# A change to a kernel

A Trainium2 kernel in raw Bass. Each change is traced through the code before it is run; then its result is given, and at the end why.

## The inputs

From the reference program:

~~~python
kernel_name = 'mk_gnn_resnorm_d2_gnn_r16_cf1a6d'
~~~

The reference program's inputs, by name, type and shape:

~~~text
x: float32 [6250, 128]
src: int32 [200000]
dst: int32 [200000]
edge_type_8: int32 [200000]
node_type_4: int32 [6250]
L0_gnn_W: float32 [128, 256]
L0_gnn_b: float32 [128]
L1_gnn_W_Q: float32 [4, 128, 128]
L1_gnn_W_K: float32 [4, 128, 128]
L1_gnn_W_V: float32 [4, 128, 128]
L1_gnn_W_edge: float32 [8, 128, 128]
L1_gnn_mu: float32 [8]
~~~

## The kernel

This version passes the check below. Parts that the changes do not touch are left out, as marked.

~~~python
from collections import namedtuple
from contextlib import ExitStack
import concourse.bass as bass
from concourse import mybir
ALU = mybir.AluOpType
ACT = mybir.ActivationFunctionType
AX = mybir.AxisListType.X
F32 = mybir.dt.float32
BF16 = mybir.dt.bfloat16
I32 = mybir.dt.int32
U32 = mybir.dt.uint32
P = 128
RUN = 8
HALF = P * RUN
BLOCK = 2 * HALF
# ... lines 16 to 22 stand in the diff
SUM_EPS = 1e-10
Pair = namedtuple("Pair", "it b v turn here")
Block = namedtuple("Block", "it b u turn here")
Tile = namedtuple("Tile", "n t k turn")
Group = namedtuple("Group", "n g k turn")
def gnn_kernel(nc, x, src, dst, etype, ntype, w0, b0, wq, wk, wv, we, mu, out):
    N, D = x.shape
    E = src.shape[0]
    NT = wq.shape[0]
    ET = we.shape[0]
    assert D == P and NT * D == 512 and ET * D == 1024
    TILES = -(-N // P)
    LAST = N - (TILES - 1) * P
    NPAD = TILES * P
    GROUPS = NPAD // WIN
    LAST_GROUP = N - (GROUPS - 1) * WIN
    NBLK = -(-E // BLOCK)
    NHALF = 2 * NBLK
    EDGE_COLS = NHALF * RUN
# ... lines 42 to 48 stand in the diff
    with ExitStack() as ctx:
        def sb(name, shape, dt=F32):
            return ctx.enter_context(nc.sbuf_tensor(name, shape, dt))
        def sem(name):
            return ctx.enter_context(nc.semaphore(name))
# ... lines 54 to 64 stand in the diff
        stage = sb("stage", [P, 4, COLS], U32)
        keysT = sb("keysT", [P, 4, 512])
        probT = sb("probT", [P, HALF])
        prob = sb("prob", [P, RUN, P])
        away = sb("away", [P, COLS, WIN], BF16)
        identf = sb("identf", [P, P])
# ... lines 71 to 77 stand in the diff
        first = sb("first", [P, NHALF])
        base_f = sb("base_f", [P, NHALF])
        base_i = sb("base_i", [1, NHALF], I32)
        plan = sb("plan", [P, 4])
        passes_i = sb("passes_i", [1, 2], I32)
        cols = sb("cols", [P, 4])
        spread = sb("spread", [P, 2, P])
        larger = sb("larger", [P, WIN])
        delta = sb("delta", [P, 2, 2, WIN])
        factor = sb("factor", [P, 2, 2, WIN])
        scaled = sb("scaled", [P, 2, 2, WIN])
# ... lines 89 to 92 left out
        stats = sb("stats", [P, 6])
        aggr = sb("aggr", [P, 2])
        rstd = sb("rstd", [P, 1])
        eps_col = sb("eps_col", [P, 1])
# ... lines 97 to 103 left out
        kv_ring = [ring[:, u * COLS * 2 * D:(u + 1) * COLS * 2 * D].rearrange("p (j c) -> p j c", c=2 * D)
                   for u in range(SLOTS1)]
        def parts(tile, at, end):
            def part(n):
# ... lines 108 to 126 left out
        attnT, attn_inverse = (idx_part(WIN) for _ in range(2))
        y_sum = idx_part(D)[0:WIN, :]
        x1_group = [idx_part(D)[0:WIN, :] for _ in range(SLOTS1)]
        y_group = [idx_part(D)[0:WIN, :] for _ in range(SLOTS1)]
        pairs = [ctx.enter_context(nc.psum_tensor(f"banks{i}", [P, 2, 512], F32)) for i in range(4)]
        bank = [pairs[i // 2][:, i % 2, :] for i in range(8)]
        pair = [b[:, :, :].rearrange("p a b -> p (a b)") for b in pairs]
        part = [bank[6][:, 0:2 * WIN], bank[7][:, P:P + 2 * WIN]]
        maxima = bank[7][:, 0:P]
# ... lines 136 to 138 left out
        consts_ready = sem("consts_ready")
# ... lines 140 to 152 left out
        l0_rows = [sem(f"l0_rows{u}") for u in range(2 * SLOTS0)]
        l0_free = [sem(f"l0_free{u}") for u in range(SLOTS0)]
# ... lines 155 to 169 left out
        x1_stored = [sem(f"x1_stored{k}") for k in range(2)]
        typed_ready = sem("typed_ready")
        typedT_ps = sem("typedT_ps")
        typedT_ready = sem("typedT_ready")
# ... lines 174 to 179 stand in the diff
        kw_low = sem("kw_low")
        kw_high = sem("kw_high")
        row_stored = [sem(f"row_stored{k}") for k in range(2)]
        l1_start = sem("l1_start")
# ... lines 184 to 193 stand in the diff
        max_ready = sem("max_ready")
        prob_ready = sem("prob_ready")
        probT_ps = sem("probT_ps")
        prob_copied = sem("prob_copied")
        spread_ready = sem("spread_ready")
        rep_ps = sem("rep_ps")
        part_ps = sem("part_ps")
# ... lines 201 to 214 stand in the diff
        def gate(e, s, value):
            e.wait_ge(s, value)
            e.sem_inc(gates_passed, 1)
        def passes(e):
            e.wait_ge(passes_ready, 1)
            return e.value_load(passes_i[0:1, 0:1], min_val=1, max_val=NPASS)
        PAIRS = [-(-(TILES - v) // 2) for v in range(2)]
        TURNS = [-(-(NBLK - u) // SLOTS1) for u in range(SLOTS1)]
        def first_sweep(e, ps_, body, end):
            def pair_(i, v, half):
                return Pair(ps_ * NBLK + i * 2, i * 2, v, ps_ * PAIRS[v] + half, half)
            def tile(t, k, half):
                return Tile(ps_ * TILES + t, t, k, ps_ * PAIRS[k] + half)
            body(pair_(0, 0, 0), None)
            with e.Fori(0, (TILES - 1) // 2) as q:
                body(pair_(q * 2 + 1, 1, q), tile(q * 2, 0, q))
                body(pair_(q * 2 + 2, 0, q + 1), tile(q * 2 + 1, 1, q))
            end(tile(TILES - 1, 0, TILES // 2))
# ... lines 233 to 252 stand in the diff
            e.dma_start(tile[:, 0:FULL * RUN].rearrange("p (h j) -> p h j", j=RUN),
                        dram[0:FULL * HALF].rearrange("(h p j) -> p h j", p=P, j=RUN)).then_inc(s, 16)
            e.dma_start(tile[0:REST // RUN, FULL * RUN:EDGE_COLS],
                        dram[FULL * HALF:E].rearrange("(p j) -> p j", j=RUN)).then_inc(s, 16)
        @block.sync
        def _(sp):
            sp.wait_ge(pads_ready, 3)
            load_edges(sp, dst_i, dst, L["dst"])
            load_edges(sp, src_idx[:, 0:EDGE_COLS].bitcast(I32), src, L["src"])
            sp.wait_ge(L["src"], 32)
            load_edges(sp, etype_i, etype, L["etype"])
            for w_s, w in ((wq_s, wq), (wk_s, wk), (wv_s, wv), (we_s, we)):
                sp.dma_start(w_s, w.rearrange("t i o -> i t o")).then_inc(L["weights"], 16)
# ... lines 266 to 271 stand in the diff
            def store(tile):
                gate(sp, x1_ready, tile.n + 1)
                sp.dma_start(x1_dram[bass.ds(tile.t * P, P), :], x1_tile[tile.k]).then_inc(x1_stored[tile.k], 16)
                gate(sp, kw_low, tile.n + 1)
# ... lines 276 to 281 stand in the diff
                    for k in range(2):
                        load_x(q * 2 + k + 1, 1 - k)
                        store(Tile(ps_ * TILES + q * 2 + k, q * 2 + k, k, None))
                for t in range(TILES - 3, TILES):
                    if t + 1 < TILES:
                        load_x(t + 1, (t + 1) % 2, P if t + 2 < TILES else LAST)
                    store(Tile(ps_ * TILES + t, t, t % 2, None))
# ... lines 289 to 295 stand in the diff
                gate(sp, y_ready, group.n + 1)
                sp.dma_start(out[bass.ds(group.g * WIN, rows), :], y_group[group.k][0:rows, :]
                             ).then_inc(y_stored[group.k], 16)
# ... lines 299 to 312 stand in the diff
        def _(pool):
            tail = slice(FULL * RUN, EDGE_COLS)
            pool.memset(dst_i[:, tail], -4096).then_inc(pads_ready, 1)
            pool.memset(src_idx[:, FULL * RUN:], 0).then_inc(pads_ready, 1)
            pool.memset(etype_i[:, tail], 0).then_inc(pads_ready, 1)
            pool.iota(iota_i[:, :], pattern=[[1, WIN]], base=0, channel_multiplier=0).then_inc(consts_ready, 1)
            pool.iota(bound_i[:, :], pattern=[[WIN, NBLK], [0, 2]], base=-WIN, channel_multiplier=0
                      ).then_inc(consts_ready, 1)
            pool.memset(identf[:, :], 0.0).then_inc(pool_step, 1)
            pool.wait_ge(pool_step, 1)
            pool.affine_select(out=identf[:, :], in_=identf[:, :], compare_op=ALU.not_equal, fill=1.0, base=0,
                               pattern=[[-1, P]], channel_multiplier=1).then_inc(consts_ready, 1)
            pool.memset(onesf[:, :], 1.0).then_inc(consts_ready, 1)
# ... lines 326 to 332 stand in the diff
                           ).then_inc(L["small"], 16)
            pool.dma_start(bias_c[:, :], b0.rearrange("(d a) -> d a", a=1)).then_inc(L["small"], 16)
            pool.dma_start(mu_b[:, :], mu.rearrange("(a d) -> a d", a=1).broadcast_to([P, ET])).then_inc(L["small"], 16)
            count = passes(pool)
            def gather(rows, table_, j, u, s):
                pool.indirect_dma_start(rows[u][:, j, :], None, table_,
                                        bass.IndirectOffsetOnAxis(ap=stage[:, u, j:j + 1], axis=0)).then_inc(s, 16)
            def l0(ps_, i, u):
                gate(pool, l0_idx, ps_ * (TILES + 1) + i * 2 + u // 2 + 1)
                gate(pool, l0_free[u], ps_ * PAIRS[u // 2] + i + 1)
# ... lines 343 to 351 stand in the diff
                                                    (SLOTS1, l1, l1_rows, l1_taken, l1_reset)):
                pool.sem_inc(reset, 1)
                with pool.Fori(0, count) as ps_:
                    with pool.Fori(0, NBLK // slots) as i:
                        for u in range(slots):
                            body(ps_, i, u)
                    for u in range(NBLK % slots):
                        body(ps_, NBLK // slots, u)
                    gate(pool, taken, ps_ + 1)
                    pool.inc_swdge_sem(rows, [16 * RUN * -(-(NBLK - k // 2) // slots) for k in range(2 * slots)],
                                       mode="sub")
                    pool.sem_inc(reset, 1)
                if body is l0:
                    pool.wait_ge(l1_start, 1)
        @block.tensor
        def _(pe):
            pe.wait_ge(consts_ready, 8)
            pe.wait_ge(L["w0"], 16)
            pe.transpose(bank[2][:, 0:P], w0_s[:, 0:D], identf[:, :])
            pe.transpose(bank[2][:, P:2 * P], w0_s[:, D:2 * D], identf[:, :]).then_inc(w0_ps, 1)
# ... lines 372 to 376 left out
            pe.matmul(bank[1][:, 0:1], onesf[:, :], plan[:, 0:1], start=True, stop=True).then_inc(inside_ps, 1)
            pe.wait_ge(w0_ready, 1)
            pe.wait_ge(L["weights"], 64)
            count = passes(pe)
            def sum_block(pair_, o):
                u = 2 * pair_.v + o
                pe.wait_ge(hot_ready, pair_.it + o + 1)
                for h in range(2):
                    pe.wait_ge(l0_rows[2 * u + h], (pair_.here + 1) * (16 * RUN))
                    for what in range(2):
                        at = (h * 2 + what) * WIN
                        for j in range(RUN):
                            mm = pe.matmul(bank[o][:, at:at + WIN],
# ... lines 390 to 392 left out
                mm.then_inc(l0_part, 1)
            def transpose_x(tile):
                pe.wait_ge(x_loaded[tile.k], (tile.turn + 1) * 16)
                pe.transpose(bank[2][:, 0:P], x_tile[tile.k], identf[:, :]).then_inc(xT_ps, 1)
            def first_product(tile):
# ... lines 398 to 400 left out
                pe.matmul(bank[2][:, 0:P], w0T[:, 1, :], meanT, start=False, stop=True).then_inc(reluT_ps, 1)
            def transpose_relu(tile):
                pe.wait_ge(relu_ready, tile.n + 1)
                pe.transpose(bank[2][:, 0:P], reluT, identf[:, :]).then_inc(relu_ps, 1)
            def transpose_typed(tile):
                pe.wait_ge(typed_ready, tile.n + 1)
                for t in range(NT):
                    tr = pe.transpose(bank[3][:, t * P:(t + 1) * P], x1_typed[:, t, :], identf[:, :])
                tr.then_inc(typedT_ps, 1)
            def project_keys(tile):
                pe.wait_ge(typedT_ready, tile.n + 1)
                for t in range(NT):
                    mm = pe.matmul(bank[4][:, 0:P], wk_s[:, t, :], x1_typedT[:, t, :], start=(t == 0), stop=(t == NT - 1))
                mm.then_inc(k_ps, 1)
                for t in range(NT):
                    mm = pe.matmul(bank[6][:, 0:P], x1_typedT[:, t, :], wv_s[:, t, :], start=(t == 0), stop=(t == NT - 1))
                mm.then_inc(v_ps, 1)
            def project_queries(tile):
                for t in range(NT):
                    mm = pe.matmul(bank[5][:, 0:P], wq_s[:, t, :], x1_typedT[:, t, :], start=(t == 0), stop=(t == NT - 1))
                mm.then_inc(q_ps, 1)
            def edge_keys(tile):
                pe.wait_ge(kT_ready, tile.n + 1)
                pe.matmul(bank[7], kT, we_s[:, 0:4, :], start=True, stop=True)
                pe.matmul(bank[3], kT, we_s[:, 4:8, :], start=True, stop=True).then_inc(kw_ps, 1)
# ... lines 426 to 440 left out
                tile_products(tile)
                project_queries(tile)
            with pe.Fori(0, count) as ps_:
                gate(pe, l0_reset, ps_ + 1)
# ... lines 445 to 450 stand in the diff
                    for q in range(2):
                        for j in range(4):
                            at = q * 512 + j * P
                            mm = pe.matmul(scores[h * WIN:(h + 1) * WIN, at:at + P], away[:, h * RUN + q * 4 + j, :],
# ... lines 455 to 465 stand in the diff
                pe.wait_ge(l1_rows[2 * new.u + h], (new.here + 1) * (16 * RUN))
                for g in range(2 * h, 2 * h + 2):
                    if g >= 2:
                        pe.wait_ge(keysT_ready, new.it * 4 + g - 1)
                    for j in range(4):
                        tr = pe.transpose(bank[g % 2][:, j * P:(j + 1) * P], kv_ring[new.u][:, g * 4 + j, 0:D],
                                          identf[:, :])
# ... lines 473 to 512 stand in the diff
                pe.sem_inc(l1_taken, 1)
        @block.scalar
        def _(act):
            act.dma_start(w0_s, w0[:, :]).then_inc(L["w0"], 16)
            act.wait_ge(w0_ps, 1)
            act.activation(w0T[:, :, :], by_type(bank[2][:, 0:2 * P]), ACT.Copy).then_inc(w0_ready, 1)
            act.wait_ge(L["small"], 64)
            act.wait_ge(L["src"], 32)
            count = passes(act)
            def copy_x(tile):
                act.wait_ge(xT_ps, tile.n + 1)
                act.activation(xT, bank[2][:, 0:P], ACT.Copy).then_inc(xT_copied, 1)
            def relu(tile):
                act.wait_ge(reluT_ps, tile.n + 1)
                act.activation(reluT, bank[2][:, 0:P], ACT.Relu, bias=bias_c[:, 0:1]).then_inc(relu_ready, 1)
            def deviation(tile):
                act.wait_ge(var_ready, tile.n + 1)
                act.activation(rstd[:, :], aggr[:, 1:2], ACT.Sqrt, bias=eps_col[:, 0:1]).then_inc(std_ready, 1)
            def copy_typed(tile):
                act.wait_ge(typedT_ps, tile.n + 1)
                act.activation(x1_typedT, by_type(bank[3]), ACT.Copy).then_inc(typedT_ready, 1)
            def copy_projected(tile):
                act.wait_ge(k_ps, tile.n + 1)
                act.activation(kT, bank[4][:, 0:P], ACT.Copy).then_inc(kT_ready, 1)
                act.wait_ge(row_stored[tile.k], (tile.turn + 1) * 16)
                act.wait_ge(v_ps, tile.n + 1)
                act.activation(kv_rows[tile.k][:, :, D:2 * D], bank[6][:, 0:P].unsqueeze(1).broadcast_to([P, ET, D]),
# ... lines 540 to 546 stand in the diff
            def stage_pair(v, b):
                act.activation(stage[:, 2 * v:2 * v + 2, :].bitcast(I32).rearrange("p a b -> p (a b)"),
                               src_idx[:, bass.ds(b * COLS, 2 * COLS)].bitcast(I32), ACT.Copy).then_inc(l0_idx, 1)
# ... lines 550 to 557 left out
            def next_pair(pair_):
                if not isinstance(pair_.b, int) or pair_.b > 0:
                    gate(act, l0_part, pair_.it)
# ... lines 561 to 565 left out
            with act.Fori(0, count) as ps_:
# ... lines 567 to 569 left out
            def stage_block(u, b):
                act.activation(stage[:, u, :].bitcast(I32), key_idx[:, bass.ds(b * COLS, COLS)].bitcast(I32), ACT.Copy
                               ).then_inc(l1_idx, 1)
            def copy_keys(new, h):
# ... lines 574 to 602 stand in the diff
            steps = [0]
            def setup(ins):
                steps[0] += 1
                ins.then_inc(setup_vec, 1)
                dve.wait_ge(setup_vec, steps[0])
            edges = lambda t: t.rearrange("p (h j) -> p h j", j=RUN)
            over = lambda t: t[:, :].unsqueeze(2).broadcast_to([P, NHALF, RUN])
            dve.wait_ge(L["dst"], 32)
            setup(dve.tensor_copy(dst_f[:, :], dst_i))
            dve.sem_inc(dst_ready, 1)
            dve.wait_ge(consts_ready, 8)
            dve.tensor_copy(iota_f[:, :], iota_i[:, :])
            dve.tensor_scalar(negid[:, :], identf[:, :], NEG, None, ALU.mult)
            dve.memset(plan[:, 3:4], 0.0)
            dve.wait_ge(first_ps, 1)
            setup(dve.tensor_copy(first[:, :], bank[0][:, 0:NHALF]))
            test, low = ring[:, 0:EDGE_COLS], base_f
# ... lines 620 to 625 left out
            dve.sem_inc(inside_ready, 1)
# ... lines 627 to 630 left out
            dve.sem_inc(passes_ready, 1)
            for u in range(SLOTS0):
                dve.sem_inc(l0_free[u], 1)
            count = passes(dve)
# ... lines 635 to 646 left out
            for e in range(ET):
                ins = dve.tensor_scalar(we_s[:, e, :], we_s[:, e, :], mu_b[:, e:e + 1], SCALE, ALU.mult, ALU.mult)
            setup(ins)
            dve.sem_inc(keys_ready, 1)
            dve.sem_inc(l0_added, 1)
            def tables(chain, ps_):
                dve.scalar_tensor_tensor(base_f[:, :], first[:, :], plan[:, 1:2],
                                         plan[:, 3:4].broadcast_to([P, NHALF]), ALU.mult, ALU.add).then_inc(chain, 1)
# ... lines 655 to 663 left out
            def bases(b):
                return [dve.value_load(base_i[0:1, bass.ds(b * 2 + h, 1)], min_val=0, max_val=NPAD) for h in range(2)]
# ... lines 666 to 668 left out
            def add_block(pair_, o):
                base = bases(pair_.b + o)
                dve.wait_ge(l0_part, pair_.it + o + 1)
                dve.sem_inc(l0_free[2 * pair_.v + o], 1)
                for h in range(2):
                    dve.wait_ge(l0_added, (pair_.it + o) * 2 + h + 1)
                    win = sums[:, :, bass.ds(base[h], WIN)]
                    dve.tensor_tensor(win, bank[o][:, h * 2 * WIN:(h + 1) * 2 * WIN].rearrange("p (a w) -> p a w", w=WIN),
                                      win, ALU.add).then_inc(l0_added, 1)
            def mean(tile, added):
                w = bass.ds(tile.t * P, P)
                def link(ins, k):
                    ins.then_inc(tile_vec, 1)
                    dve.wait_ge(tile_vec, tile.n * 6 + k)
# ... lines 683 to 688 left out
                dve.tensor_tensor(meanT, summed, alone, ALU.add).then_inc(mean_ready, 1)
            def norm_x1(tile):
                def link(ins, k):
                    ins.then_inc(tile_vec, 1)
                    dve.wait_ge(tile_vec, tile.n * 6 + k)
                dve.wait_ge(relu_ps, tile.n + 1)
                link(dve.tensor_tensor(summed, bank[2][:, 0:P], x_tile[tile.k], ALU.add), 4)
                dve.bn_stats(stats[:, :], summed).then_inc(tile_vec, 1)
                gate(dve, tile_vec, tile.n * 6 + 5)
                dve.bn_aggr(aggr[:, :], stats[:, :]).then_inc(var_ready, 1)
                dve.wait_ge(std_ready, tile.n + 1)
                link(dve.reciprocal(rstd[:, :], rstd[:, :]), 6)
                dve.wait_ge(x1_stored[tile.k], (tile.turn + 1) * 16)
# ... lines 702 to 704 left out
                for t in range(NT):
                    m = ntype_m[:, bass.ds(tile.t, 1), t:t + 1].rearrange("p a b -> p (a b)")
                    ins = dve.tensor_scalar(x1_typed[:, t, :], x1_tile[tile.k], m, None, ALU.mult)
                ins.then_inc(typed_ready, 1)
            def copy_rows(tile):
                dve.wait_ge(kw_ps, tile.n + 1)
                dve.wait_ge(row_stored[tile.k], (tile.turn + 1) * 16)
                dve.tensor_copy(kv_rows[tile.k][:, 0:4, 0:D], by_type(bank[7])).then_inc(kw_low, 1)
            with dve.Fori(0, count) as ps_:
                tables(l0_tables, ps_)
                def l0(pair_, tile):
# ... lines 716 to 718 left out
                    if tile:
                        finish_tile(tile, pair_.it * 2 + 3)
                    add_block(pair_, 1)
                def finish_tile(tile, added):
                    mean(tile, added)
                    norm_x1(tile)
                    copy_rows(tile)
# ... lines 726 to 739 stand in the diff
                group_link(group, dve.reciprocal(attn_inverse, attn_inverse), 2)
                dve.tensor_tensor(attnT, sums[:, 0, win], attn_inverse, ALU.mult).then_inc(attn_ready, 1)
            def finish(group):
# ... lines 743 to 820 stand in the diff
            setup(dve.memset(negmax[:, :], -FLOOR))
            with dve.Fori(0, count) as ps_:
                tables(l1_tables, ps_)
                second_sweep(dve, ps_, l1)
_INS = ["x", "src", "dst", "edge_type_8", "node_type_4", "L0_gnn_W", "L0_gnn_b", "L1_gnn_W_Q", "L1_gnn_W_K",
        "L1_gnn_W_V", "L1_gnn_W_edge", "L1_gnn_mu"]
def kernel(**inputs):
# ... lines 828 to 833 left out
    for name in _INS:
        a = _np.ascontiguousarray(inputs[name])
        arrays[f"in_{name}_dram"] = a
        args.append(nc.dram_tensor(f"in_{name}_dram", a.shape, _mybir.dt.from_np(a.dtype), kind="ExternalInput").ap())
# ... lines 838 to 841 left out
~~~

## The check

Each version is built for the chip and then run in the instruction-level simulator with its race detector on. The run must end, and the outputs must be finite and agree with the reference within bounds. A version can fail by a data race, a semaphore race, a deadlock, NaN or inf, wrong values, a read of memory that it has not written, or a refusal by the build. The simulator fills memory that was never written with NaN and refuses most reads of bytes that still belong to an earlier tile.

## Change 1, to the kernel above

~~~diff
--- before.py
+++ after.py
@@ -16,7 +16,9 @@
 COLS = 2 * RUN
 WIN = 64
 SLOTS0 = 4
-SLOTS1 = 3
+SLOTS1 = 4
+AHEAD = SLOTS1 - 1
+SUM_LINKS = 4
 NEG = -1.0e30
 FLOOR = -1.0e9
 LN_EPS = 1e-5
@@ -42,7 +44,7 @@
     FULL = E // HALF
     REST = E - FULL * HALF
     assert FULL == NHALF - 1 and REST % RUN == 0 and REST > 0
-    assert NBLK == GROUPS and LAST_GROUP > 0 and NBLK % 4 == 2 and NBLK % SLOTS1 == 2
+    assert NBLK == GROUPS and LAST_GROUP > 0 and NBLK % SLOTS0 == 2 and NBLK % SLOTS1 == 2
     NPASS = NPAD // WIN + 1
     NACC = NPAD + WIN
     SCALE = float(D) ** -0.5
@@ -54,11 +56,12 @@
         table = nc.dram_tensor("kv_table", (NPAD * ET, 2 * D), F32, kind="Internal").ap()
         table_rows = table.rearrange("(n e) c -> n (e c)", e=ET)
         x1_dram = nc.dram_tensor("x1_rows", (NPAD, D), F32, kind="Internal").ap()
+        q_dram = nc.dram_tensor("queries_t", (D, NACC), F32, kind="Internal").ap()
         sums = sb("sums", [P, 2, NACC])
         negmax = sb("negmax", [P, NACC])
-        queries_all = sb("queries_all", [P, NACC])
+        q_tile = sb("q_tile", [P, 2, P])
         src_idx = sb("src_idx", [P, EDGE_COLS + 2 * COLS], U32)
-        key_idx = sb("key_idx", [P, EDGE_COLS + 2 * COLS], U32)
+        key_idx = sb("key_idx", [P, EDGE_COLS + AHEAD * COLS], U32)
         dst_f = sb("dst_f", [P, EDGE_COLS])
         rel = sb("rel", [P, EDGE_COLS])
         ring = sb("ring", [P, SLOTS1 * COLS * 2 * D])
@@ -71,7 +74,7 @@
         negid = sb("negid", [P, P], BF16)
         onesf = sb("onesf", [P, P])
         onesb = sb("onesb", [P, P], BF16)
-        queries = sb("queries", [P, 2, WIN])
+        queries = sb("queries", [P, SLOTS1, 2, WIN])
         iota_i = sb("iota_i", [P, WIN], I32)
         iota_f = sb("iota_f", [P, WIN])
         bound_i = sb("bound_i", [P, NHALF], I32)
@@ -174,6 +177,8 @@
         k_ps = sem("k_ps")
         q_ps = sem("q_ps")
         q_copied = sem("q_copied")
+        q_stored = [sem(f"q_stored{k}") for k in range(2)]
+        q_pad = sem("q_pad")
         v_ps = sem("v_ps")
         kT_ready = sem("kT_ready")
         kw_ps = sem("kw_ps")
@@ -184,10 +189,9 @@
         l1_tables = sem("l1_tables")
         l1_idx = sem("l1_idx")
         l1_rows = [sem(f"l1_rows{u}") for u in range(2 * SLOTS1)]
-        l1_free = [sem(f"l1_free{u}") for u in range(2 * SLOTS1)]
         away_ready = sem("away_ready")
         away_used = sem("away_used")
-        queries_ready = sem("queries_ready")
+        q_loaded = [sem(f"q_loaded{u}") for u in range(SLOTS1)]
         keysT_ps = sem("keysT_ps")
         keysT_ready = sem("keysT_ready")
         score_ps = sem("score_ps")
@@ -201,14 +205,16 @@
         delta_ready = sem("delta_ready")
         factor_ready = sem("factor_ready")
         l1_vec = sem("l1_vec")
+        sums_vec = sem("sums_vec")
         l1_taken = sem("l1_taken")
         l1_reset = sem("l1_reset")
         x1_loaded = [sem(f"x1_loaded{k}") for k in range(SLOTS1)]
         attn_ready = sem("attn_ready")
         attn_ps = sem("attn_ps")
+        y_summed = sem("y_summed")
+        y_vec = sem("y_vec")
+        y_std = sem("y_std")
         group_vec = sem("group_vec")
-        group_var = sem("group_var")
-        group_std = sem("group_std")
         y_ready = sem("y_ready")
         y_stored = [sem(f"y_stored{k}") for k in range(SLOTS1)]
         block = ctx.enter_context(nc.Block())
@@ -233,20 +239,25 @@
         def second_sweep(e, ps_, body):
             def blk(b, u, turn):
                 return Block(ps_ * NBLK + b, b, u, ps_ * TURNS[u] + turn, turn)
-            def step(i, v, group):
-                u = (v + 1) % SLOTS1
-                body(blk(i * SLOTS1 + v + 1, u, i + (v + 1) // SLOTS1), blk(i * SLOTS1 + v, v, i), group)
-            body(blk(0, 0, 0), None, None)
-            for v in range(SLOTS1):
-                step(0, v, nodes(ps_, 0, 0, 0) if v == 2 else None)
+            def at(i, n):
+                v, up = n % SLOTS1, n // SLOTS1
+                return blk(i * SLOTS1 + n, v, i + up)
+            def group_at(i, n):
+                v, up = n % SLOTS1, n // SLOTS1
+                return nodes(ps_, i * SLOTS1 + n, v, i + up)
+            def step(i, n, low, high):
+                there = lambda m: low <= m < high
+                body(at(i, n + 1) if there(n + 1) else None, at(i, n) if there(n) else None,
+                     at(i, n - 1) if there(n - 1) else None, group_at(i, n - 2) if there(n - 2) else None,
+                     group_at(i, n - 3) if there(n - 3) else None)
+            for n in range(-1, SLOTS1):
+                step(0, n, 0, NBLK)
             with e.Fori(1, NBLK // SLOTS1) as i:
                 for v in range(SLOTS1):
-                    step(i, v, nodes(ps_, i * SLOTS1 + v - 2, (v + 1) % SLOTS1, i - 1 + (v + 1) // SLOTS1))
+                    step(i, v, -SLOTS1, 2 * SLOTS1)
             last = NBLK // SLOTS1
-            body(blk(NBLK - 1, 1, last), blk(NBLK - 2, 0, last), nodes(ps_, GROUPS - 4, 1, last - 1))
-            body(None, blk(NBLK - 1, 1, last), nodes(ps_, GROUPS - 3, 2, last - 1))
-            for g in range(GROUPS - 2, GROUPS):
-                body(None, None, nodes(ps_, g, g % SLOTS1, g // SLOTS1))
+            for n in range(5):
+                step(last, n, -SLOTS1, NBLK % SLOTS1)
         def nodes(ps_, g, k, turn):
             return Group(ps_ * GROUPS + g, g, k, ps_ * TURNS[k] + turn)
         def load_edges(e, tile, dram, s):
@@ -266,6 +277,9 @@
             for k in range(2):
                 sp.sem_inc(row_stored[k], 16)
                 sp.sem_inc(x1_stored[k], 16)
+                sp.sem_inc(q_stored[k], 16)
+            sp.wait_ge(consts_ready, 8)
+            sp.dma_start(q_dram[:, NPAD:NACC], queries[:, 0, 0, :]).then_inc(q_pad, 16)
             count = passes(sp)
             def load_x(t, k, rows=P):
                 sp.dma_start(x_tile[k][0:rows, :], x[bass.ds(t * P, rows), :]).then_inc(x_loaded[k], 16)
@@ -276,6 +290,8 @@
                 gate(sp, kw_high, tile.n + 1)
                 sp.dma_start(table_rows[bass.ds(tile.t * P, P), :], kv_rows[tile.k].rearrange("p e c -> p (e c)")
                              ).then_inc(row_stored[tile.k], 16)
+                gate(sp, q_copied, tile.n + 1)
+                sp.dma_start(q_dram[:, bass.ds(tile.t * P, P)], q_tile[:, tile.k, :]).then_inc(q_stored[tile.k], 16)
             with sp.Fori(0, count) as ps_:
                 load_x(0, 0)
                 with sp.Fori(0, (TILES - 3) // 2) as q:
@@ -289,7 +305,14 @@
             for k in range(2):
                 sp.wait_ge(row_stored[k], count * (16 * PAIRS[k]) + 16)
                 sp.wait_ge(x1_stored[k], count * (16 * PAIRS[k]) + 16)
+                sp.wait_ge(q_stored[k], count * (16 * PAIRS[k]) + 16)
+            sp.wait_ge(q_pad, 16)
             sp.sem_inc(l1_start, 1)
+            def load_queries(b, u, it):
+                gate(sp, score_ps, it + 1)
+                for h in range(2):
+                    base = sp.value_load(base_i[0:1, bass.ds(b * 2 + h, 1)], min_val=0, max_val=NPAD)
+                    sp.dma_start(queries[:, u, h, :], q_dram[:, bass.ds(base, WIN)]).then_inc(q_loaded[u], 16)
             def load_group(g, k):
                 sp.dma_start(x1_group[k], x1_dram[bass.ds(g * WIN, WIN), :]).then_inc(x1_loaded[k], 16)
             def store_group(group, rows=WIN):
@@ -299,14 +322,26 @@
             for k in range(SLOTS1):
                 sp.sem_inc(y_stored[k], 16)
             with sp.Fori(0, count) as ps_:
-                load_group(0, 0)
-                with sp.Fori(0, GROUPS // SLOTS1) as i:
-                    for k in range(SLOTS1):
-                        load_group(i * SLOTS1 + k + 1, (k + 1) % SLOTS1)
-                        store_group(nodes(ps_, i * SLOTS1 + k, k, 0))
-                load_group(GROUPS - 1, 1)
-                store_group(nodes(ps_, GROUPS - 2, 0, 0))
-                store_group(nodes(ps_, GROUPS - 1, 1, 0), LAST_GROUP)
+                def serve(i, v):
+                    load_queries(i * SLOTS1 + v, v, ps_ * NBLK + (i * SLOTS1 + v))
+                    load_group(i * SLOTS1 + v, v)
+                gate(sp, l1_tables, ps_ * 3 + 3)
+                for v in range(SLOTS1):
+                    serve(0, v)
+                with sp.Fori(1, GROUPS // SLOTS1) as i:
+                    for v in range(SLOTS1):
+                        load_queries(i * SLOTS1 + v, v, ps_ * NBLK + (i * SLOTS1 + v))
+                        store_group(nodes(ps_, i * SLOTS1 + (v - SLOTS1), v, 0))
+                        load_group(i * SLOTS1 + v, v)
+                last = GROUPS // SLOTS1
+                for n in range(SLOTS1 + 2):
+                    if n < 2:
+                        load_queries(last * SLOTS1 + n, n, ps_ * NBLK + (last * SLOTS1 + n))
+                    g = last * SLOTS1 + n - SLOTS1
+                    store_group(nodes(ps_, g, n % SLOTS1, 0), WIN if g < GROUPS - 1 else LAST_GROUP)
+                    if n < 2:
+                        load_group(last * SLOTS1 + n, n)
+                gate(sp, l1_taken, ps_ + 1)
             for k in range(SLOTS1):
                 gate(sp, y_stored[k], count * (16 * TURNS[k]) + 16)
         @block.gpsimd
@@ -326,7 +361,7 @@
             pool.memset(onesb[:, :], 1.0).then_inc(consts_ready, 1)
             pool.memset(eps_col[:, :], LN_EPS).then_inc(consts_ready, 1)
             pool.memset(key_idx[:, EDGE_COLS:], 0).then_inc(consts_ready, 1)
-            pool.memset(queries_all[:, NPAD:NACC], 0.0).then_inc(consts_ready, 1)
+            pool.memset(queries[:, 0, 0, :], 0.0).then_inc(consts_ready, 1)
             pool.dma_start(ntype_i[:, 0:TILES - 1], ntype[0:(TILES - 1) * P].rearrange("(t p) -> p t", p=P),
                            allow_slow_non_contiguous=True).then_inc(L["small"], 16)
             pool.dma_start(ntype_i[0:LAST, TILES - 1:TILES], ntype[(TILES - 1) * P:N].rearrange("(p t) -> p t", t=1)
@@ -343,9 +378,9 @@
                 for j in range(COLS):
                     gather(x_ring, x, j, u, l0_rows[2 * u + j // RUN])
             def l1(ps_, i, u):
-                gate(pool, l1_idx, ps_ * (NBLK + 2) + i * SLOTS1 + u + 1)
+                gate(pool, l1_idx, ps_ * (NBLK + AHEAD) + i * SLOTS1 + u + 1)
                 for h in range(2):
-                    gate(pool, l1_free[2 * u + h], ps_ * TURNS[u] + i + 1)
+                    gate(pool, part_ps, ps_ * (2 * NBLK) + i * (2 * SLOTS1) + 2 * u + h + 1)
                     for j in range(RUN):
                         gather(kv_ring, table, h * RUN + j, u, l1_rows[2 * u + h])
             for slots, body, rows, taken, reset in ((SLOTS0, l0, l0_rows, l0_taken, l0_reset),
@@ -445,6 +480,8 @@
                 first_sweep(pe, ps_, l0, l0_end)
                 pe.sem_inc(l0_taken, 1)
             scores, probs = pair[1], pair[2]
+            pe.sem_inc(part_ps, 2 * SLOTS1)
+            pe.sem_inc(score_ps, SLOTS1)
             def mask(new):
                 pe.wait_ge(away_ready, new.it + 1)
                 for h in range(2):
@@ -455,11 +492,11 @@
                                            negid[:, :], start=(j == 0), stop=False, skip_group_check=True)
                 mm.then_inc(away_used, 1)
             def score(old):
-                pe.wait_ge(queries_ready, old.it + 1)
+                pe.wait_ge(q_loaded[old.u], (old.turn + 1) * 32 if isinstance(old.turn, int) else old.turn * 32 + 32)
                 for g in range(4):
                     h, q = g // 2, g % 2
                     pe.wait_ge(keysT_ready, old.it * 4 + g + 1)
-                    mm = pe.matmul(scores[h * WIN:(h + 1) * WIN, q * 512:(q + 1) * 512], queries[:, h, :],
+                    mm = pe.matmul(scores[h * WIN:(h + 1) * WIN, q * 512:(q + 1) * 512], queries[:, old.u, h, :],
                                    keysT[:, g, :], start=False, stop=True, skip_group_check=True)
                 mm.then_inc(score_ps, 1)
             def transpose_keys(new, h):
@@ -473,40 +510,49 @@
                     tr.then_inc(keysT_ps, 1)
             def attn_rows(group):
                 pe.wait_ge(attn_ready, group.n + 1)
-                pe.matmul(bank[4][0:WIN, 0:P], attnT, identf[:, :], start=True, stop=True).then_inc(attn_ps, 1)
-            def l1(new, old, group):
+                pe.wait_ge(y_summed, group.n + 1)
+                pe.matmul(bank[0][0:WIN, 0:P], attnT, identf[:, :], start=True, stop=True).then_inc(attn_ps, 1)
+            def values(older):
+                pe.wait_ge(prob_copied, older.it * 2 + 2)
+                for h in range(2):
+                    if h:
+                        pe.wait_ge(delta_ready, older.it * 2 + 2)
+                    for j in range(RUN):
+                        mm = pe.matmul(part[h][:, 0:WIN], kv_ring[older.u][:, h * RUN + j, D:2 * D],
+                                       prob[:, j, h * WIN:(h + 1) * WIN], start=(j == 0), stop=(j == RUN - 1))
+                    mm.then_inc(part_ps, 1)
+            def transpose_prob(old):
+                pe.wait_ge(prob_ready, old.it + 1)
+                for j in range(RUN):
+                    tr = pe.transpose(probs[:, j * P:(j + 1) * P], probT[:, j * P:(j + 1) * P], identf[:, :])
+                tr.then_inc(probT_ps, 1)
+            def replicate(old):
+                pe.wait_ge(spread_ready, old.it + 1)
+                pe.matmul(maxima, onesf[:, :], spread[:, 0, :], start=True, stop=True)
+                for h in (1, 0):
+                    mm = pe.matmul(part[h][:, WIN:2 * WIN], onesf[:, :], spread[:, 1, h * WIN:(h + 1) * WIN],
+                                   start=True, stop=True)
+                    if h == 0:
+                        mm.then_inc(rep_ps, 1)
+            def l1(new, old, older, divided, finished):
                 if old:
                     score(old)
+                if finished:
+                    attn_rows(finished)
+                if older:
+                    values(older)
                 if new:
+                    if finished:
+                        pe.wait_ge(y_summed, finished.n + 2)
                     transpose_keys(new, 0)
+                    transpose_keys(new, 1)
                 if old:
-                    pe.wait_ge(prob_ready, old.it + 1)
-                    for j in range(RUN):
-                        tr = pe.transpose(probs[:, j * P:(j + 1) * P], probT[:, j * P:(j + 1) * P], identf[:, :])
-                    tr.then_inc(probT_ps, 1)
-                    pe.wait_ge(spread_ready, old.it + 1)
-                    pe.matmul(maxima, onesf[:, :], spread[:, 0, :], start=True, stop=True)
-                    for h in (1, 0):
-                        mm = pe.matmul(part[h][:, WIN:2 * WIN], onesf[:, :], spread[:, 1, h * WIN:(h + 1) * WIN],
-                                       start=True, stop=True)
-                        if h:
-                            mm.then_inc(rep_ps, 1)
+                    transpose_prob(old)
+                    if older:
+                        pe.wait_ge(sums_vec, older.it * SUM_LINKS + SUM_LINKS)
+                    replicate(old)
                 if new:
                     mask(new)
-                if old:
-                    pe.wait_ge(prob_copied, old.it * 2 + 2)
-                if group:
-                    attn_rows(group)
-                if old:
-                    for h in range(2):
-                        if h:
-                            pe.wait_ge(delta_ready, old.it * 2 + 2)
-                        for j in range(RUN):
-                            mm = pe.matmul(part[h][:, 0:WIN], kv_ring[old.u][:, h * RUN + j, D:2 * D],
-                                           prob[:, j, h * WIN:(h + 1) * WIN], start=(j == 0), stop=(j == RUN - 1))
-                        mm.then_inc(part_ps, 1)
-                if new:
-                    transpose_keys(new, 1)
             with pe.Fori(0, count) as ps_:
                 gate(pe, l1_reset, ps_ + 1)
                 second_sweep(pe, ps_, l1)
@@ -540,7 +586,8 @@
                                ACT.Copy)
             def copy_queries(tile):
                 act.wait_ge(q_ps, tile.n + 1)
-                act.activation(queries_all[:, bass.ds(tile.t * P, P)], bank[5][:, 0:P], ACT.Copy).then_inc(q_copied, 1)
+                act.wait_ge(q_stored[tile.k], (tile.turn + 1) * 16)
+                act.activation(q_tile[:, tile.k, :], bank[5][:, 0:P], ACT.Copy).then_inc(q_copied, 1)
             def copy_high(tile):
                 act.wait_ge(kw_ps, tile.n + 1)
                 act.activation(kv_rows[tile.k][:, 4:8, 0:D], by_type(bank[3]), ACT.Copy).then_inc(kw_high, 1)
@@ -574,29 +621,27 @@
                 for g in range(2 * h, 2 * h + 2):
                     act.wait_ge(keysT_ps, new.it * 4 + g + 1)
                     act.activation(keysT[:, g, :], bank[g % 2], ACT.Copy).then_inc(keysT_ready, 1)
-            def l1(new, old, group):
+            def l1(new, old, older, divided, finished):
                 if new:
-                    stage_block((new.u + 2) % SLOTS1, new.b + 2)
+                    stage_block((new.u + AHEAD) % SLOTS1, new.b + AHEAD)
                 if old:
                     act.wait_ge(max_ready, old.it + 1)
                     act.activation(probT[:, :], pair[1], ACT.Exp, bias=cols[:, 1:2], accum_out=cols[:, 2:3]
                                    ).then_inc(prob_ready, 1)
+                if finished:
+                    act.wait_ge(y_vec, finished.n * 3 + 2)
+                    act.activation(rstd[0:WIN, :], aggr[0:WIN, 1:2], ACT.Sqrt, bias=eps_col[0:WIN, 0:1]).then_inc(y_std, 1)
                 if new:
                     copy_keys(new, 0)
+                    copy_keys(new, 1)
                 if old:
                     act.wait_ge(probT_ps, old.it + 1)
                     act.activation(prob[:, 0:4, :].rearrange("p a b -> p (a b)"), bank[4], ACT.Copy).then_inc(prob_copied, 1)
                     act.wait_ge(delta_ready, old.it * 2 + 2)
                     act.activation(factor[:, :, :, :], delta[:, :, :, :], ACT.Exp).then_inc(factor_ready, 1)
-                if group:
-                    act.wait_ge(group_var, group.n + 1)
-                    act.activation(rstd[0:WIN, :], aggr[0:WIN, 1:2], ACT.Sqrt, bias=eps_col[0:WIN, 0:1]
-                                   ).then_inc(group_std, 1)
-                if new:
-                    copy_keys(new, 1)
             with act.Fori(0, count) as ps_:
-                stage_block(0, 0)
-                stage_block(1, 1)
+                for u in range(AHEAD):
+                    stage_block(u, u)
                 second_sweep(act, ps_, l1)
         @block.vector
         def _(dve):
@@ -726,14 +771,13 @@
                 def l0_end(tile):
                     finish_tile(tile, (ps_ + 1) * (2 * NBLK) + 1)
                 first_sweep(dve, ps_, l0, l0_end)
-            for u in range(2 * SLOTS1):
-                dve.sem_inc(l1_free[u], 1)
             dve.memset(sums[:, :, :], 0.0)
             setup(dve.memset(plan[:, 3:4], 0.0))
             dve.sem_inc(away_used, 1)
+            dve.sem_inc(y_summed, 1)
             def group_link(group, ins, j):
                 ins.then_inc(group_vec, 1)
-                dve.wait_ge(group_vec, group.n * 5 + j)
+                dve.wait_ge(group_vec, group.n * 2 + j)
             def divide(group):
                 win = bass.ds(group.g * WIN, WIN)
                 group_link(group, dve.tensor_scalar(attn_inverse, sums[:, 1, win], SUM_EPS, None, ALU.add), 1)
@@ -743,78 +787,78 @@
                 dve.wait_ge(x1_loaded[group.k], (group.turn + 1) * 16)
                 dve.sem_inc(gates_passed, 1)
                 dve.wait_ge(attn_ps, group.n + 1)
-                group_link(group, dve.tensor_tensor(y_sum, bank[4][0:WIN, 0:P], x1_group[group.k], ALU.add), 3)
-                dve.bn_stats(stats[0:WIN, :], y_sum).then_inc(group_vec, 1)
-                gate(dve, group_vec, group.n * 5 + 4)
-                dve.bn_aggr(aggr[0:WIN, :], stats[0:WIN, :]).then_inc(group_var, 1)
-                dve.wait_ge(group_std, group.n + 1)
-                group_link(group, dve.reciprocal(rstd[0:WIN, :], rstd[0:WIN, :]), 5)
+                dve.tensor_tensor(y_sum, bank[0][0:WIN, 0:P], x1_group[group.k], ALU.add).then_inc(y_summed, 1)
+                dve.wait_ge(y_summed, group.n + 2)
+                dve.bn_stats(stats[0:WIN, :], y_sum).then_inc(y_vec, 1)
+                gate(dve, y_vec, group.n * 3 + 1)
+                dve.bn_aggr(aggr[0:WIN, :], stats[0:WIN, :]).then_inc(y_vec, 1)
+            def normalise(group):
+                dve.wait_ge(y_std, group.n + 1)
+                dve.reciprocal(rstd[0:WIN, :], rstd[0:WIN, :]).then_inc(y_vec, 1)
+                gate(dve, y_vec, group.n * 3 + 3)
                 dve.wait_ge(y_stored[group.k], (group.turn + 1) * 16)
                 dve.tensor_scalar(y_group[group.k], y_sum, aggr[0:WIN, 0:1], rstd[0:WIN, 0:1], ALU.subtract, ALU.mult
                                   ).then_inc(y_ready, 1)
-            def l1(new, old, group):
-                K = 9
-                k = [0]
+            def l1(new, old, older, divided, finished):
+                K = 5
+                k, j = [0], [0]
                 def link(ins):
                     k[0] += 1
                     ins.then_inc(l1_vec, 1)
                     dve.wait_ge(l1_vec, old.it * K + k[0])
-                def take_queries():
-                    new_base = bases(new.b)
-                    for h in range(2):
-                        ins = dve.tensor_copy(queries[:, h, :], queries_all[:, bass.ds(new_base[h], WIN)])
-                    ins.then_inc(queries_ready, 1)
+                def sum_link(ins):
+                    j[0] += 1
+                    ins.then_inc(sums_vec, 1)
+                    dve.wait_ge(sums_vec, older.it * SUM_LINKS + j[0])
                 def mark_away(it, b):
                     dve.wait_ge(away_used, it + 1)
                     member(away[:, :, :], b, ALU.not_equal).then_inc(away_ready, 1)
-                if not old:
-                    if group:
-                        divide(group)
-                        finish(group)
-                    else:
-                        mark_away(new.it, 0)
-                        take_queries()
-                        mark_away(new.it + 1, 1)
-                    return
-                dve.wait_ge(score_ps, old.it + 1)
-                link(dve.reduce_max(cols[:, 0:1], pair[1], AX))
-                dve.tensor_scalar(cols[:, 1:2], cols[:, 0:1], FLOOR, -1.0, ALU.max, ALU.mult).then_inc(max_ready, 1)
-                dve.wait_ge(max_ready, old.it + 1)
-                dve.tensor_scalar(spread[:, 0, :], identf[:, :], cols[:, 1:2], None, ALU.mult)
-                if new:
-                    take_queries()
-                dve.wait_ge(prob_ready, old.it + 1)
-                dve.tensor_scalar(spread[:, 1, :], identf[:, :], cols[:, 2:3], None, ALU.mult).then_inc(spread_ready, 1)
-                if group:
-                    divide(group)
-                dve.wait_ge(probT_ps, old.it + 1)
-                dve.tensor_copy(prob[:, 4:8, :].rearrange("p a b -> p (a b)"), bank[5]).then_inc(prob_copied, 1)
-                base = bases(old.b)
-                dve.wait_ge(rep_ps, old.it + 1)
-                for h in range(2):
-                    win = bass.ds(base[h], WIN)
-                    new_max = maxima[:, h * WIN:(h + 1) * WIN]
-                    link(dve.tensor_tensor(larger[:, :], new_max, negmax[:, win], ALU.min))
-                    dve.tensor_tensor(delta[:, h, 0, :], larger[:, :], negmax[:, win], ALU.subtract)
-                    dve.tensor_tensor(delta[:, h, 1, :], larger[:, :], new_max, ALU.subtract).then_inc(delta_ready, 1)
-                    gate(dve, delta_ready, old.it * 2 + h + 1)
-                    link(dve.tensor_copy(negmax[:, win], larger[:, :]))
-                if new and not (isinstance(new.b, int) and new.b == NBLK - 1):
-                    mark_away(new.it + 1, new.b + 1)
-                if group:
-                    finish(group)
-                dve.wait_ge(factor_ready, old.it + 1)
-                for h in range(2):
-                    win = bass.ds(base[h], WIN)
-                    dve.tensor_tensor(scaled[:, 0, :, :], sums[:, :, win],
-                                      factor[:, h, 0, :].unsqueeze(1).broadcast_to([P, 2, WIN]), ALU.mult)
-                    dve.wait_ge(part_ps, old.it * 2 + h + 1)
-                    dve.sem_inc(l1_free[2 * old.u + h], 1)
-                    link(dve.tensor_tensor(scaled[:, 1, :, :],
-                                           part[h].rearrange("p (a w) -> p a w", w=WIN),
-                                           factor[:, h, 1, :].unsqueeze(1).broadcast_to([P, 2, WIN]), ALU.mult))
-                    link(dve.tensor_tensor(sums[:, :, win], scaled[:, 0, :, :], scaled[:, 1, :, :], ALU.add))
-                assert k[0] == K
+                if new and not old:
+                    mark_away(new.it, 0)
+                    mark_away(new.it + 1, 1)
+                if old:
+                    dve.wait_ge(score_ps, old.it + SLOTS1 + 1)
+                    link(dve.reduce_max(cols[:, 0:1], pair[1], AX))
+                    dve.tensor_scalar(cols[:, 1:2], cols[:, 0:1], FLOOR, -1.0, ALU.max, ALU.mult).then_inc(max_ready, 1)
+                    dve.wait_ge(max_ready, old.it + 1)
+                    dve.tensor_scalar(spread[:, 0, :], identf[:, :], cols[:, 1:2], None, ALU.mult)
+                if finished:
+                    finish(finished)
+                if older:
+                    base = bases(older.b)
+                    dve.wait_ge(factor_ready, older.it + 1)
+                    for h in range(2):
+                        win = bass.ds(base[h], WIN)
+                        dve.tensor_tensor(scaled[:, 0, :, :], sums[:, :, win],
+                                          factor[:, h, 0, :].unsqueeze(1).broadcast_to([P, 2, WIN]), ALU.mult)
+                        dve.wait_ge(part_ps, older.it * 2 + h + 2 * SLOTS1 + 1)
+                        sum_link(dve.tensor_tensor(scaled[:, 1, :, :],
+                                                   part[h].rearrange("p (a w) -> p a w", w=WIN),
+                                                   factor[:, h, 1, :].unsqueeze(1).broadcast_to([P, 2, WIN]), ALU.mult))
+                        sum_link(dve.tensor_tensor(sums[:, :, win], scaled[:, 0, :, :], scaled[:, 1, :, :], ALU.add))
+                    assert j[0] == SUM_LINKS
+                if divided:
+                    divide(divided)
+                if finished:
+                    normalise(finished)
+                if old:
+                    dve.wait_ge(prob_ready, old.it + 1)
+                    dve.tensor_scalar(spread[:, 1, :], identf[:, :], cols[:, 2:3], None, ALU.mult).then_inc(spread_ready, 1)
+                    dve.wait_ge(probT_ps, old.it + 1)
+                    dve.tensor_copy(prob[:, 4:8, :].rearrange("p a b -> p (a b)"), bank[5]).then_inc(prob_copied, 1)
+                    base = bases(old.b)
+                    dve.wait_ge(rep_ps, old.it + 1)
+                    for h in range(2):
+                        win = bass.ds(base[h], WIN)
+                        new_max = maxima[:, h * WIN:(h + 1) * WIN]
+                        link(dve.tensor_tensor(larger[:, :], new_max, negmax[:, win], ALU.min))
+                        dve.tensor_tensor(delta[:, h, 0, :], larger[:, :], negmax[:, win], ALU.subtract)
+                        dve.tensor_tensor(delta[:, h, 1, :], larger[:, :], new_max, ALU.subtract).then_inc(delta_ready, 1)
+                        gate(dve, delta_ready, old.it * 2 + h + 1)
+                        link(dve.tensor_copy(negmax[:, win], larger[:, :]))
+                    assert k[0] == K
+                    if new and not (isinstance(new.b, int) and new.b == NBLK - 1):
+                        mark_away(new.it + 1, new.b + 1)
                 dve.sem_inc(gates_passed, 1)
             gate(dve, q_copied, count * TILES)
             dve.wait_ge(l1_start, 1)
~~~

### Trace

1. The diff in order.
   - `SLOTS1` goes 3→4; `AHEAD`=3 and `SUM_LINKS`=4 are new.
   - `queries_all` moves to DRAM `q_dram` through `q_tile`; `key_idx` has a pad of 3 blocks; `queries` has 4 slots.
   - Semaphores: `q_stored`, `q_pad`, `q_loaded`, `sums_vec`, `y_summed`, `y_vec`, `y_std` come in; `l1_free`, `queries_ready`, `group_var`, `group_std` go.
   - `second_sweep` becomes a five-stage pipeline (new, old, older, divided, finished).
   - SP stores and loads queries and reorders the groups; Pool gates on `part_ps`.
   - PE moves `attn_rows` to bank 0 and `values` a step later. ACT and DVE follow.

2. Sweep indices. Prologue n=-1..3: n=-1 has new 0; n=2 has new 3, old 2, older 1, divided 0; n=3 adds finished 0. The loop i=1.. runs n=0..3 with all roles; finished at n=0 is i*4-3, slot 1, turn i-1. The tail n=0..4 has bounds [-4,2): n=0 new=NBLK-1, n=1 old=NBLK-1, n=2 older=NBLK-1, n=3 divided=NBLK-1, n=4 finished=NBLK-1. Every block and group takes each role once.

3. Space. The asserts (NBLK=GROUPS, remainder 2 by 3 and by 4) do not print N. Growth is ring 16384 + `q_tile` 1024 + `queries` 1536 + `key_idx` 64 = 19008 B per partition, against NACC*4 removed. With N = 6250 from the input shapes, NACC is 6336, so 25344 B are removed and the change takes less space than before. Two more `x1_group` and two more `y_group` come from `idx_part`, whose lines are left out, so its room is undecided.

4. Query path to DRAM. Does every byte read exist? SP waits `consts_ready` 8, whose eighth increment is among the Pool memsets that now include `queries[:, 0, 0, :]`, then writes columns NPAD:NACC. Tiles write the rest: ACT waits `q_stored[k]` (turn+1)*16 against the 16 seeded, and SP stores after `gate(sp, q_copied, tile.n + 1)`. Before `l1_start`, SP waits count*16*PAIRS+16 per slot and `q_pad` 16. Full DMA completion counts, as the Trainium skill's DMA page requires, cover all of `q_dram`; base ≤ NPAD keeps the window within NACC.

5. Query loads. `base_i` is read by SP after `l1_tables` ps*3+3; the chain's later increments are in left-out lines. Block b waits `score_ps` ≥ it+1 with 4 seeded: block 4 needs 5, the score of block 0, the last reader of slot 0. PE waits `q_loaded` turn*32+32, both DMAs. At a pass change the count names NBLK-4, not the slot's last user NBLK-2. Is that a race? `gate(sp, l1_taken, ps_ + 1)` follows PE waits on the last groups' `attn_ready`, which follow every score. Ordered.

6. Gather reuse without `l1_free`. Pool waits `part_ps` 2b+h+1 with 8 seeded: block 4, h=0 needs 9, values of block 0, h=0. Key transposes of that slot are earlier on PE, whose matmuls complete in order. At a pass change NBLK-4 is again the wrong slot, but Pool also waits `l1_taken` and ACT's first new `stage_block`, which follows the last group's `y_vec`. That closes both the ring slot and bank 0 for the first transposes of the next pass.

7. Stage slots. At step n ACT writes slot n%4 with block n+4-0, that is new.b+3. The gather of block n has finished, since ACT copied all four key groups of n in step n-1. The per-pass count is 3+NBLK, matching Pool's `NBLK + AHEAD`. The highest block staged is NBLK+2, ending at EDGE_COLS+48, the new size.

8. Bank 0. `attn_rows` writes `bank[0][0:WIN, 0:P]` after `score(old)` waited `keysT_ready` old.it*4+4, so ACT has copied g=2 out. The transposes of new wait `y_summed` finished.n+2, the seed 1 plus the read by DVE. A collision with the DVE read is excluded. Inside `transpose_keys`, g=2 and g=3 wait for the copies of g=0 and g=1.

9. Banks 6 and 7. In step n, `values(n-1)` h=0 writes bank 6 while DVE may still read maxima in bank 7; h=1 waits `delta_ready` older*2+2, after both reads. DVE reads `part[0]` while PE writes bank 7: different banks. `replicate(n)` waits `sums_vec` older*4+4, all four sum links, before overwriting. `rep_ps` now fires on h=0, the last in order (1, 0). The Trainium skill's PSUM page says a start clears bits, not data, over the bank; the replicate columns therefore survive the `values` groups, and no accumulation group is interleaved with another in a bank.

10. Other buffers. `prob` of n is rewritten after `probT_ps` n, which follows values(n-1) on PE. `probs` banks 4 and 5 wait `prob_copied` through `values(older)`. `delta` is rewritten after DVE's `factor_ready` wait for older; `factor` after `delta_ready` of old, behind the sums. `attnT` is rewritten by `divide` after `finish` waited `attn_ps`.

11. Counts. `l1_vec`: reduce 1 plus 2 per h = 5 = K. `sums_vec`: 4. `group_vec`: 2. `y_vec`: stats, aggr, reciprocal = 3, with waits at +1, +2, +3. `score_ps` on DVE is it+5 with the seed 4. `part_ps` on DVE is 2it+h+9 with the seed 8. All agree.

12. Values. The old code divided group old-2 before adding old, after block g+1; now group n-2 is divided after adding n-1=g+1. The same sums are used.

13. Deadlock. SP: loads queries b, stores group b-4 (normalised in step b-1, which needs queries b-1 already loaded), then group b. Step b needs x1 group b-3, loaded. ACT waits bn_aggr before copying keys; DVE's `finish` needs only attn rows and x1. `normalise` waits the Sqrt, which precedes ACT's key copies. `mark_away(n+2)` waits mask n+1, at the end of PE's same step, whose `away_ready` came one step earlier. No cycle. Tail stores run NBLK-6..NBLK-1 and continue the loop, which ends at NBLK-7.

14. Weighing. No fault is established; left-out allocation and `l1_tables` lines remain. The riskiest access is the DVE read of bank 0 beside the key transposes, closed by `pe.wait_ge(y_summed, finished.n + 2)`. The forecast is that the version passes.

Verdict before the run: it passes the check (chance of passing: 83 in 100).

### Result

The version failed with a data race.

~~~text
RaceCondition: Single-core race (core 0)
WRITE(src_idx) without proper synchronization with prior op READ(src_idx) which is DVE instruction #3902, but this WRITE is only synchronized with DVE instructions through #3901.
Prior Instruction I-6177 : DVE TensorScalarPtr wait:S[y_stored3]>=R[DVE_tmp_5952] out=[dt.float32@src_idx_set+1152:[[1600, 64], [1, 128]]] in=[dt.float32@src_idx_set+128:[[1600, 64], [1, 128]], dt.float32@aggr_set:[[2, 64], [1, 1]], dt.float32@rstd_set:[[1, 64], [1, 1]]] op0=AluOpType.subtract reverse0=False op1=AluOpType.mult reverse1=False apply_transpose=False is_tensor_scalar_addr=False is_scalar_tensor_tensor=False is_tensor_tensor_scan=False negate_second_output=False  update:S[y_ready]++1
Current Instruction I-6186 : DVE TensorTensor wait:S[attn_ps]>=R[DVE_tmp_5771] out=[dt.float32@src_idx_set+128:[[1600, 64], [1, 128]]] in=[dt.float32@banks0_set:[[1024, 64], [1, 128]], dt.float32@src_idx_set+256:[[1600, 64], [1, 128]]] op=AluOpType.add  update:S[y_summed]++1
~~~

## Trying a fix

The prior instruction, #3902, waits on `y_stored3` and reads `y_sum`, the view at `src_idx_set+128`: it is the `tensor_scalar` of `normalise`. The current one waits on `attn_ps` and writes that view: the add of the next `finish`. DVE is synchronized only through #3901. In tail step n=2 the finished group is NBLK-3, slot 3, and `old` is None, so no later `link` wait covers #3902 before step n=3 runs `finish`. Steps n=3 and n=4 repeat the slip. Formerly `divide`, with its `group_vec` wait, stood between two groups; the change puts it before `normalise`. A repair must order that read before the next write. A wait on `y_ready` at the end of `normalise` covers every step, and its count is never zero.

~~~diff
--- before.py
+++ after.py
@@ -800,4 +800,5 @@
                 dve.tensor_scalar(y_group[group.k], y_sum, aggr[0:WIN, 0:1], rstd[0:WIN, 0:1], ALU.subtract, ALU.mult
                                   ).then_inc(y_ready, 1)
+                dve.wait_ge(y_ready, group.n + 1)
             def l1(new, old, older, divided, finished):
                 K = 5
~~~

`y_ready` rises once per group, on the very `tensor_scalar` that reads `y_sum`, so group.n + 1 proves that read complete before any later `finish`. The instruction needs nothing from later DVE work, so the wait adds no cycle; SP's counts and the space stay unchanged. The remaining `stats`, `aggr` and `rstd` reuses are behind `y_summed` and `y_vec` waits. The chief risk is another race in the tail or at a pass change that the first message hid. Chance of passing: 84 in 100.

The patched version passed the check.

The run confirms the race on `y_sum` and shows no second fault behind it; the patched version was not run on a chip. One sentence before the run goes too far: the slip is between the `normalise` of tail step n=2 and the `finish` of n=3, and once more between n=3 and n=4. The read of step n=4 is followed by no `finish` in its pass, and in the next pass `link` waits come before the first `finish`. The patch cures the fault. It also holds DVE in steps where the `link` waits already covered the read, which is more order than the race needs. The same wait with count `group.n`, before the add in `finish`, would come later.

## Why change 1 failed

The rule comes from the check: between two compute instructions on VectorE, a write that follows a read of the same bytes needs a wait or an explicit drain that covers the read's completion, and program order does not count. The wait may name the reader's own increment or that of a later compute instruction on that engine, or an increment of another engine that is itself ordered after one of these.

In the passing kernel the waits of `group_link` in `divide` did this in the tail. With the change, the `link` waits under `if old:` do it while blocks still arrive, and nothing does once they run out.

The Trainium skill's VectorE page reports stale data for a read after a write on that engine with no semaphore between. The order here is a write after a read, so that measurement does not show harm on a chip.

The trace in hindsight. Step 10, "Other buffers", lists `prob`, `probs`, `delta`, `factor` and `attnT` but never `y_sum`. Step 11 recounts `y_vec` and stops at the reciprocal, though the last reader of `y_sum` is the next arithmetic instruction, signalled on `y_ready`.

The printed code shows it: `y_sum = idx_part(D)[0:WIN, :]` has one copy, and the tail roles of step 2 leave tail steps 2 and 3 without an `old`. Step 14's "No fault is established" falls with this, and its choice of the bank 0 read as the riskiest access looked at the wrong side of the same add: its output was the race.

Step 3 also miscounts: with `SLOTS1` going from 3 to 4, `x1_group` and `y_group` each gain one part from `idx_part`, not two. This had no part in the failure. The NBLK-4 reasoning in step 5 holds.

To carry over. When a pipeline is split so that a stage with waits moves ahead of another, take each single-copy scratch buffer and find the wait between its last read and its next write on the same engine, in the drain steps where the other roles are absent.
